# A change to a kernel

A Trainium2 kernel in raw Bass. Each change is traced through the code before it is run; then its result is given, and at the end why.

## The kernel

This version passes the check below. Parts that the changes do not touch are left out, as marked.

~~~python
from contextlib import ExitStack
import concourse.bass as bass
from concourse import mybir
F32 = mybir.dt.float32
BF16 = mybir.dt.bfloat16
I32 = mybir.dt.int32
ALU = mybir.AluOpType
ACT = mybir.ActivationFunctionType
AX_X = mybir.AxisListType.X
P = 128
EPS = 1e-5
TINY = 1e-20
TILES = 4
GROUP = TILES * P
U = 4
KEEP = 3
WIN = 64
BEYOND = 64
WIDE = 256
EARLY = 3
def gnn_kernel(nc, E, x, xt, src, dst, dst_rows, ea, W1, b1, g1, be1, W2, b2, g2, be2, Wl, bl, out):
    N, F = x.shape
    NG, FE = ea.shape[0], ea.shape[1] // 2
    H2 = W2.shape[1] // P
    NT = 25
    PN = N // NT
    NI = NG // U
    assert F == P and FE * 2 == P and NT * PN == N and NG == NI * U and H2 == 2
    assert (NG - 1) * GROUP < E <= NG * GROUP
    YROWS = 25 * P
    NB = (N + WIDE) // WIDE
    NAGG = NB * WIDE
    assert NAGG >= N + WIN and NI % 2 == 0
    CH = 4 * PN
    CHUNKS = [(c, min(CH, N - c)) for c in range(0, N, CH)]
    NC = len(CHUNKS)
    DVE_MEAN = 2
    DVE_RELU = 4
    BATCH = [(t, min(4, NT - t)) for t in range(0, NT, 4)]
    XLOADS = [BATCH[0:1], BATCH[1:2], BATCH[2:4], BATCH[4:]]
    YSAVES = [BATCH[0:2], BATCH[2:4], BATCH[4:6], BATCH[6:]]
    ytab = nc.dram_tensor("ytab", (YROWS, F), F32, kind="Internal").ap()
    h2x_dram = nc.dram_tensor("h2x_dram", (P, H2, N), F32, kind="Internal").ap()
    spill = nc.dram_tensor("spill", (NI, P, TILES * F), F32, kind="Internal").ap()
    rc_dram = nc.dram_tensor("rc_dram", (N,), F32, kind="Internal").ap()
    hot_dram = nc.dram_tensor("hot_dram", (NI, P, U * TILES * WIN), BF16, kind="Internal").ap()
    ctx = ExitStack()
    with ctx:
        def sb(name, shape, dt=F32):
            return ctx.enter_context(nc.sbuf_tensor(name, shape, dt))
        def pb(name, shape):
            return ctx.enter_context(nc.psum_tensor(name, shape, F32))
        def sem(name):
            return ctx.enter_context(nc.semaphore(name))
        GF = TILES * F
        res = sb("res", [P, NI * KEEP * GF])
        work = sb("work", [P, 6, GF])
        away = work[:, 0, :]
# ... lines 59 to 64 left out
        eat = work2
# ... lines 66 to 68 left out
        agg = sb("agg", [P, NAGG])
# ... lines 70 to 75 left out
        w1e = sb("w1e", [P, 2, F])
        iota = sb("iota", [P, WIN])
# ... lines 78 to 80 left out
        col = sb("col", [P, 24])
# ... lines 82 to 84 left out
        RCN = NI // 2 - 5
        XTP = NT // RCN
        RCP = 5
        RCW = N // RCP
        CUTS = [(0, PN // 16 * 16), (PN // 16 * 16, PN)]
        NODEIN = 16 * ((H2 + len(CUTS)) * (RCN + 1) + 3 + 3 * H2)
        TAB = 16 * (len(CUTS) * len(YSAVES) + 1)
# ... lines 92 to 95 left out
        at = NI * KEEP * GF
        def tail(n):
            nonlocal at
            at -= n
            return res[:, at:at + n]
        xt0 = tail(N)
        ysb = tail(NT * F)
        dsti = tail(TILES * NG)
        drow = tail(GROUP)
        drowb = tail(P)
# ... lines 106 to 111 left out
        def head(n):
            nonlocal near
            near += n
            return res[:, near - n:near]
# ... lines 116 to 133 left out
        XP = 10
        XW = XP * NT
        XN = PN // XP
        XLAST = (PN - XN * XP) * NT
        w2x = agg[:, 0:H2 * P]
        h2x = agg[:, 3 * GF:3 * GF + H2 * XW]
        xgt = [agg[:, (1 + k) * GF:(2 + k) * GF] for k in range(2)]
        assert H2 * XW <= 512 and XLAST and XN + 1 <= (NI * KEEP * GF - N) // (KEEP * GF) - 1
        psT = [pb(f"psT{i}", [P, 512]) for i in range(2)]
        psH = [pb(f"psH{i}", [P, GF]) for i in range(2)]
        psC = [pb(f"psC{i}", [P, GF]) for i in range(2)]
        psS = pb("psS", [P, 512])
        psX = pb("psX", [P, 512])
        psA = [psH[0], psH[1], psC[0], psC[1]]
        psP = [psH[0], psH[1], psT[0], psC[1]]
        negu = psX[:, 0:F].unsqueeze(1).broadcast_to([P, TILES, F])
        COLS = [(k, min(512, NAGG - k)) for k in range(0, NAGG, 512)]
        psK = [psT[1], psC[0], psH[0], psH[1]]
        assert NG <= P and WIN * U <= 512
        BANK = [psT[0], psT[1], psS] + psA
        s_x = [sem(f"x_loaded{k}") for k in range(len(XLOADS))]
# ... lines 155 to 157 left out
        s_src = sem("src_loaded")
# ... lines 159 to 163 left out
        s_rowf = sem("rows_as_float")
        s_rowt = sem("rows_turned")
        s_idx = sem("indices_ready")
        s_yps = sem("y_psum")
        s_ysb = sem("y_ready")
        s_zr = sem("zeros_ready")
        s_tab = sem("table_written")
# ... lines 171 to 174 left out
        prod_ready = sem("ea_product_ready")
        gathered = [sem(f"gathered{i}") for i in range(U)]
# ... lines 177 to 179 left out
        h_ready = sem("h_ready")
        sq_ready = sem("sq_ready")
        h_summed = sem("h_summed")
        sq_summed = sem("sq_summed")
        s_folded = sem("sums_folded")
        spilled = sem("spilled")
# ... lines 186 to 190 left out
        cnt_summed = sem("cnt_columns_summed")
# ... lines 192 to 241 left out
        s_out = sem("out_written")
        C_SUM, C_G, C_BE, C_B1, C_M, C_Q, C_V, C_SD, C_R, C_S, C_T, C_U, C_AG = range(13)
        k2 = col[:, 14:20]
        def c(i, n=1):
            return col[:, i:i + n]
        def resg(i, q):
            return res[:, bass.ds((i * KEEP + q) * GF, GF)]
        def slot(i, q):
            return resg(i, q) if q < KEEP else away
        def sq_fold(k):
            return sq[:, 0, k * F:(k + 1) * F]
        def tiles(g):
            return g.rearrange("p (j f) -> p j f", j=TILES)
        def first(i, q, back_by):
            return isinstance(i, int) and U * i + q < back_by
        def normalise(act, b, zv, zov):
            t0, n = BATCH[b]
            act.wait_ge(s_ln, b + 1)
            for t in range(t0, t0 + n):
                act.activation(zov[:, t, :], zv[:, t, :], ACT.Identity, bias=nm3[0:PN, t:t + 1],
                               scale=rs3[0:PN, t:t + 1]).then_inc(s_zo, 1)
        def counts_out(q):
            q.dma_start(cntc[0:PN, :], cnt[0:1, 0:N]).then_inc(s_cc, 16)
        def counts_to_dram(q):
            q.wait_ge(s_rc, 2)
            q.dma_start(rc_dram.rearrange("(p t) -> p t", t=NT), cntc[0:PN, :]).then_inc(s_rcd, 16)
        def counts_back(q, k):
            if k == 0:
                q.wait_ge(s_rcd, 16)
                q.wait_ge(agg_set, 2)
            cut = slice(k * RCW, (k + 1) * RCW)
            q.dma_start(cnt[:, cut], rc_dram[cut].partition_broadcast(P)).then_inc(s_rcb, 16)
        def invert_counts(dve):
            dve.wait_ge(s_cc, 16)
            dve.tensor_scalar(cntc[0:PN, :], cntc[0:PN, :], 1.0, None, ALU.max).then_inc(s_rc, 1)
            dve.wait_ge(s_rc, 1)
            dve.reciprocal(cntc[0:PN, :], cntc[0:PN, :]).then_inc(s_rc, 1)
# ... lines 279 to 324 left out
        def _(sp):
# ... lines 326 to 337 left out
            def load_ea(i, q):
                if not first(i, q, U):
                    sp.wait_ge(prod_ready, U * i + q - U + 1)
                sp.dma_start(eat[:, q, :], ea[bass.ds(i * U + q, 1), :, :].rearrange("g p e -> (g p) e")
                             ).then_inc(ea_loaded[q], 16)
# ... lines 343 to 347 left out
            for part in YSAVES:
                t, n = part[0][0], sum(w for _, w in part)
                done += len(part)
                sp.wait_ge(s_ysb, done)
                for a, b in CUTS:
                    sp.dma_start(yv[a:b, t:t + n, :], ysv[a:b, t:t + n, :]).then_inc(s_tab, 16)
            for k, v in enumerate((g2, be2, b2)):
                for h in range(H2):
                    sp.dma_start(k2[:, 2 * k + h:2 * k + h + 1],
                                 v[h * P:(h + 1) * P].rearrange("(p a) -> p a", a=1)).then_inc(s_nodein, 16)
            def place_counts(i):
                bases = [sp.value_load(basei[0:1, U * i + q:U * i + q + 1], min_val=0, max_val=N) for q in range(U)]
                sp.wait_ge(cnt_copied, i + 1)
                for q in range(U):
                    g = U * i + q
                    sp.dma_start(cnt[g:g + 1, bass.ds(bases[q], WIN)], cnts[:, q * WIN:(q + 1) * WIN]
                                 ).then_inc(cnt_placed, 16)
            sp.wait_ge(s_idx, 1)
            for i in range(1, NI):
                for q in range(U):
                    load_ea(i, q)
                place_counts(i - 1)
            place_counts(NI - 1)
            sp.wait_ge(spilled, 16 * NI)
            sp.wait_ge(hot_saved, 16 * NI)
            sp.wait_ge(s_folded, 3)
            wide = sp.value_load(rowi[0:1, 0:1], min_val=0, max_val=N)
            def load_hot(i, par):
                sp.dma_start((hotb, hotb2)[par][:, :, :].rearrange("p q w -> p (q w)"),
                             hot_dram[bass.ds(i, 1), :, :].rearrange("a p w -> (a p) w")
                             ).then_inc(hot_back[par], 16)
            def load_back(i):
                sp.wait_ge(m_ready, U * i + 1)
                sp.sem_inc(slot_passed, 1)
                sp.wait_ge(reload, 16 * (i + 1))
                sp.sem_inc(slot_passed, 1)
                sp.dma_start(resg(i, 0), spill[bass.ds(i + 1, 1), :, :].rearrange("a p f -> (a p) f")
                             ).then_inc(reload, 16)
            h2v = h2.rearrange("p (h t c) -> p h t c", h=H2, t=NT)
            xnv2 = xn[0:PN, :].rearrange("p (t f) -> p t f", t=NT)
            def load_nodes(k, half):
                for h in range(H2 if half == 0 else 0):
                    sp.dma_start(h2v[:, h, bass.ds(k * XTP, XTP), :],
                                 h2x_dram[:, h, bass.ds(k * XTP * PN, XTP * PN)].rearrange("p (t c) -> p t c", c=PN)
                                 ).then_inc(s_nodein, 16)
                if half == 1:
                    for a, b in CUTS:
                        sp.dma_start(xnv2[a:b, bass.ds(k * XTP, XTP), :],
                                     x[bass.ds(k * XTP * PN, XTP * PN), :].rearrange("(t p) f -> p t f", p=PN)[a:b]
                                     ).then_inc(s_nodein, 16)
            def load_rest():
                for h in range(H2):
                    sp.dma_start(h2v[:, h, RCN * XTP:NT, :],
                                 h2x_dram[:, h, RCN * XTP * PN:N].rearrange("p (t c) -> p t c", c=PN)
                                 ).then_inc(s_nodein, 16)
                for a, b in CUTS:
                    sp.dma_start(xnv2[a:b, RCN * XTP:NT, :],
                                 x[RCN * XTP * PN:N, :].rearrange("(t p) f -> p t f", p=PN)[a:b]).then_inc(s_nodein, 16)
            def load_weights():
                sp.dma_start(w2, W2[F:2 * F, :]).then_inc(s_nodein, 16)
                sp.dma_start(wl.rearrange("p (k c) -> p k c", k=H2), Wl.rearrange("(k p) c -> p k c", k=H2)
                             ).then_inc(s_nodein, 16)
                sp.dma_start(blr[0:PN, :], bl.partition_broadcast(PN)).then_inc(s_nodein, 16)
# ... lines 411 to 417 left out
                def load_step(i, par):
                    sp.wait_ge(hotf_ready, U * (i - 1))
                    sp.sem_inc(slot_passed, 1)
                    load_hot(i, par)
                    load_back(i - 1)
# ... lines 423 to 455 left out
            for b, (t, n) in enumerate(BATCH):
                sp.wait_ge(s_zo, t + n)
                for c0, c1 in CUTS:
                    sp.dma_start(ov[c0:c1, t:t + n, :], zov[c0:c1, t:t + n, :]).then_inc(s_out, 16)
            sp.wait_ge(s_out, 16 * len(CUTS) * len(BATCH))
        @block.gpsimd
        def _(pool):
            pool.memset(ident[:, :], 0.0).then_inc(s_pool, 1)
            pool.wait_ge(s_pool, 1)
            pool.affine_select(out=ident[:, :], in_=ident[:, :], compare_op=ALU.not_equal, fill=1.0, base=0,
                               pattern=[[-1, P]], channel_multiplier=1).then_inc(s_ident, 1)
            pool.memset(zeros, 0.0).then_inc(s_zr, 1)
            pool.iota(iota[:, :], [[1, WIN]], base=0, channel_multiplier=0,
                      allow_small_or_imprecise_dtypes=True)
            pool.memset(onesb[:, :], 1.0)
            pool.memset(onesf, 1.0).then_inc(s_onesf, 1)
            pool.memset(ones[:, :], 1.0)
            pool.memset(epsc[:, :], EPS)
            pool.drain().then_inc(s_set, 1)
            def gather_x(q):
                rows = slot(0, q)
                for j in range(TILES):
                    pool.indirect_dma_start(
                        rows[:, j * F:(j + 1) * F], None, x,
                        bass.IndirectOffsetOnAxis(ap=srci[:, j, q:q + 1], axis=0)
                    ).then_inc(x_gathered[q], 16)
            def gather(i, q):
                g = U * i + q
                if i >= 2:
                    pool.wait_ge(h_ready, g - U + 1)
                if q == KEEP and i:
                    pool.wait_ge(spilled, 16 * i)
                    pool.wait_ge(sq_ready, g - U + 1)
                    pool.wait_ge(h_summed, g - U + 1)
                if (i + 1) * KEEP * GF > NI * KEEP * GF - N and q == 0:
                    pool.wait_ge(x_ps, XN + 1)
                rows = res[:, (i * KEEP + q) * GF:(i * KEEP + q + 1) * GF] if q < KEEP else away
                for j in range(TILES):
                    pool.indirect_dma_start(
                        rows[:, j * F:(j + 1) * F], None, ytab,
                        bass.IndirectOffsetOnAxis(ap=srci[:, j, g:g + 1], axis=0)
                    ).then_inc(gathered[q], 16)
            pool.wait_ge(s_src, 16)
            for q in range(EARLY):
                if q == EARLY - 1:
                    pool.wait_ge(s_yps, len(BATCH))
                gather_x(q)
            pool.wait_ge(s_tab, TAB)
            pool.wait_ge(s_idx, 1)
            for i in range(NI):
                for q in range(EARLY if i == 0 else 0, U):
                    gather(i, q)
            def add_window(i, q):
                g = U * i + q
                base = nc.values_load(basei[0:1, bass.ds(g, 1)], engines=(mybir.EngineType.Pool,), min_val=0,
                                      max_val=N, skip_runtime_bounds_check_because="dst holds node numbers")
                pool.wait_ge(wsum_ready, g + 1)
                if not first(i, q, 1):
                    pool.wait_ge(agg_added, g)
                w = agg[:, bass.ds(base, WIN)]
                pool.tensor_tensor(w, w, wsum[:, q, :], ALU.add).then_inc(agg_added, 1)
# ... lines 517 to 534 left out
        def _(pe):
            pe.wait_ge(s_ident, 1)
            def spread_bases():
                pe.wait_ge(s_rowf, 2)
                pe.matmul(psT[0][:, 0:NG], drowb[0:NG, :], ident[0:NG, 0:NG], start=True, stop=True)
                pe.transpose(psT[1][0:1, 0:NG], rowst[0:NG, 2:3], ident[0:NG, 0:NG]).then_inc(s_rowt, 1)
            xtv = xt0.rearrange("f (t p) -> f t p", t=NT)
            LISTS = len(BATCH) - 1
            for b, (t0, n) in enumerate(BATCH):
                pe.wait_ge(s_x[next(k for k, part in enumerate(XLOADS) if BATCH[b] in part)], 16)
                if b == 0:
                    pe.wait_ge(s_wsgn, 1)
                if b == LISTS:
                    spread_bases()
                if b >= 2:
                    pe.wait_ge(s_ysb, b - 1)
                for t in range(n):
                    last = pe.matmul(psH[b % 2][0:PN, t * F:(t + 1) * F], xtv[:, t0 + t, :], w1x[:, :],
                                     start=True, stop=True)
                last.then_inc(s_yps, 1)
            pe.wait_ge(s_idx, 1)
            pe.wait_ge(s_set, 1)
            pe.wait_ge(s_wsgn, 2)
            def product(i, q):
                g = U * i + q
                pe.wait_ge(ea_loaded[q], 16 * (i + 1))
                if not first(i, q, U):
                    pe.wait_ge(h_ready, g - U + 1)
                for b in range(2):
                    last = pe.matmul(psP[q][:, b * 2 * F:(b + 1) * 2 * F], eat[:, q, b * P:(b + 1) * P],
                                     w1e[:, :, :].rearrange("p a f -> p (a f)"), start=True, stop=True)
                last.then_inc(prod_ready, 1)
            def turn_first(q):
                if q < EARLY:
                    pe.wait_ge(x_gathered[q], 64)
                    if q >= 2:
                        pe.wait_ge(xg_copied, q - 1)
                    for j in range(TILES):
                        last = pe.transpose(psC[q % 2][:, j * P:(j + 1) * P], slot(0, q)[:, j * F:(j + 1) * F],
                                            ident[:, :])
                    last.then_inc(xg_turned, 1)
            def product_first(q):
                pe.wait_ge(ea_loaded[q], 16)
                if q == 0:
                    pe.wait_ge(s_ysb, len(BATCH))
                if q == 2:
                    pe.wait_ge(s_idx, 1)
                for b in range(2):
                    last = pe.matmul(psP[q][:, b * 2 * F:(b + 1) * 2 * F], eat[:, q, b * P:(b + 1) * P],
                                     w1e[:, :, :].rearrange("p a f -> p (a f)"), start=(b == 0), stop=(q >= EARLY and b == 1))
                if q < EARLY:
                    pe.wait_ge(xg_copied, q + 1)
                    for j in range(TILES):
                        last = pe.matmul(psP[q][:, j * F:(j + 1) * F], xgt[q % 2][:, j * P:(j + 1) * P], w1x[:, :],
                                         start=False, stop=(j == TILES - 1))
                last.then_inc(prod_ready, 1)
            def counts(i):
                pe.wait_ge(hotb_ready, U * (i + 1))
                if not (isinstance(i, int) and i == 0):
                    pe.wait_ge(cnt_copied, i)
                for j in range(TILES):
                    last = pe.matmul(psC[0][:, 0:U * WIN].rearrange("p (q w) -> p q w", q=U), onesb[:, :],
                                     hotb[:, :, j * WIN:(j + 1) * WIN], start=(j == 0), stop=(j == TILES - 1))
                last.then_inc(cnt_ps, 1)
            def x_product(k, n):
                if not (isinstance(k, int) and k == 0):
                    pe.wait_ge(x_out, H2 * k)
                for h in range(H2):
                    last = pe.matmul(psT[1][:, h * XW:h * XW + n * NT].rearrange("o (p t) -> o p t", t=NT), w2x[:, h * P:(h + 1) * P],
                                     xtv[:, :, bass.ds(k * XP, n)].rearrange("f t p -> f p t"), start=True, stop=True)
                last.then_inc(x_ps, 1)
            def edge_step(i):
                for q in range(U):
                    product(i, q)
                counts(i)
            turn_first(0)
            for q in range(U):
                if q < U - 1:
                    turn_first(q + 1)
                product_first(q)
            counts(0)
            x_product(0, XP)
            edge_step(1)
            with pe.Fori(2, XN + 1) as i:
                x_product(i - 1, XP)
                edge_step(i)
            x_product(XN, PN - XN * XP)
            with pe.Fori(XN + 1, NI) as i:
                edge_step(i)
            pe.wait_ge(cnt_placed, 16 * NG)
            pe.wait_ge(s_onesf, 1)
            pe.wait_ge(x_out, H2 * (XN + 1))
            pe.wait_ge(h_ready, NG - 2)
            for n, (c0, cw) in enumerate(COLS):
                if n >= len(psK):
                    pe.wait_ge(cnt_whole, n - len(psK) + 1)
                pe.matmul(psK[n % len(psK)][:, 0:cw], onesf[0:NG, :], cnt[0:NG, c0:c0 + cw], start=True, stop=True
                          ).then_inc(cnt_summed, 1)
            for k in range(2):
                pe.wait_ge(s_folded, k + 1)
                last = pe.matmul(psT[0][:, k:k + 1], sq_fold(k), ones[:, :], start=True, stop=True)
            last.then_inc(s_folded, 1)
            pe.wait_ge(s_uin, 1)
            pe.matmul(psX[:, 0:F], onesf, work[:, 3, 0:F], start=True, stop=True).then_inc(s_ups, 1)
            wide = pe.value_load(rowi[0:1, 0:1], min_val=0, max_val=N)
            def window_sum(i, q):
                g = U * i + q
                pe.wait_ge(m_ready, g + 1)
                pe.wait_ge(hotf_ready, g + 1)
                if not first(i, q, 4):
                    pe.wait_ge(wsum_ready, g - 3)
                for j in range(TILES):
                    n = min(WIN + BEYOND, (TILES - j) * WIN)
                    last = pe.matmul(psA[q][:, 0:n], mx[:, q, j * F:(j + 1) * F], hotf[:, q, j * WIN:j * WIN + n],
                                     start=(j == 0), stop=(j == TILES - 1))
                last.then_inc(summed, 1)
# ... lines 651 to 688 left out
            def bias(b):
                for t in range(BATCH[b][1]):
                    pe.matmul(BANK[b][0:PN, t * F:(t + 1) * F], ident[0:PN, 0:PN], blr[0:PN, :], start=(t == 0),
                              stop=False)
# ... lines 693 to 697 left out
            for b, (t0, n) in enumerate(BATCH):
                pe.wait_ge(s_h2r, b + 1 if b < DVE_RELU else H2 * (b + 1) - DVE_RELU)
                pe.wait_ge(s_h2rd, min(b + 1, DVE_RELU))
                for t in range(n):
                    o = BANK[b][0:PN, t * F:(t + 1) * F]
                    for h in range(H2):
                        n0 = h * N + (t0 + t) * PN
                        last = pe.matmul(o, h2r[:, n0:n0 + PN], wl[:, h * F:(h + 1) * F], start=False,
                                         stop=(t == n - 1 and h == H2 - 1))
                last.then_inc(s_ops, 1)
                if 1 <= b < len(BATCH) - 3:
                    bias(b + 3)
        @block.scalar
        def _(act):
            act.dma_start(gbc, g1.partition_broadcast(P)).then_inc(s_w1x, 16)
            act.dma_start(srci[:, :, :], src).then_inc(s_src, 16)
            act.dma_start(w1x[:, :], W1[0:F, :]).then_inc(s_w1x, 16)
            act.dma_start(drow[0:NG, :].bitcast(I32), dst_rows).then_inc(s_rows, 16)
            act.dma_start(dsti.bitcast(I32).rearrange("p (j g) -> p j g", j=TILES), dst).then_inc(s_rows, 16)
            for b, (t, n) in enumerate(BATCH):
                act.wait_ge(s_yps, b + 1)
                act.activation(ysb[0:PN, t * F:(t + n) * F], psH[b % 2][0:PN, 0:n * F], ACT.Copy).then_inc(s_ysb, 1)
            def x_rows_out(q):
                act.wait_ge(xg_turned, q + 1)
                if q >= 2:
                    act.wait_ge(prod_ready, q - 1)
                act.activation(xgt[q % 2], psC[q % 2][:, :], ACT.Copy).then_inc(xg_copied, 1)
            def squares(i, q):
                g = U * i + q
                act.wait_ge(h_ready, g + 1)
                if q == KEEP:
                    act.dma_start(spill[bass.ds(i, 1), :, :].rearrange("a p f -> (a p) f"), away).then_inc(spilled, 16)
                elif q == KEEP - 1:
                    act.wait_ge(hotb_ready, U * i + U)
                    act.dma_start(hot_dram[bass.ds(i, 1), :, :].rearrange("a p w -> (a p) w"),
                                  hotb[:, :, :].rearrange("p q w -> p (q w)")).then_inc(hot_saved, 16)
                if not first(i, q, 2):
                    act.wait_ge(sq_summed, g - 1)
                act.activation(sq[:, q % 2, :], slot(i, q), ACT.Square).then_inc(sq_ready, 1)
            def x_product_out(k, n):
                act.wait_ge(x_ps, k + 1)
                if not (isinstance(k, int) and k == 0):
                    act.wait_ge(x_saved, 16 * k)
                for h in range(H2):
                    act.activation(h2x[:, h * XW:h * XW + n * NT], psT[1][:, h * XW:h * XW + n * NT], ACT.Copy).then_inc(x_out, 1)
                act.wait_ge(x_out, H2 * (k + 1))
                act.dma_start(h2x_dram[:, :, bass.ds(k * XW, n * NT)],
                              h2x.rearrange("p (h c) -> p h c", h=H2)[:, :, 0:n * NT]).then_inc(x_saved, 16)
            def counts_out_row(i):
                act.wait_ge(cnt_ps, i + 1)
                if not (isinstance(i, int) and i == 0):
                    act.wait_ge(cnt_placed, 16 * U * i)
                act.activation(cnts, psC[0][0:1, 0:U * WIN], ACT.Copy).then_inc(cnt_copied, 1)
            def whole_counts(n):
                c0, cw = COLS[n]
                act.wait_ge(cnt_summed, n + 1)
                act.activation(cnt[:, c0:c0 + cw], psK[n % len(psK)][:, 0:cw], ACT.Copy).then_inc(cnt_whole, 1)
            def edge_step(i, k=None, n=XP):
                for q in range(U):
                    if isinstance(i, int) and i == 0 and q + 1 < EARLY:
                        x_rows_out(q + 1)
                    squares(i, q)
                    if q == 0 and not (isinstance(i, int) and i == 0):
                        counts_out_row(i - 1)
                    if isinstance(i, int) and i == NI - 1 and q == 1:
                        counts_out_row(i)
                    if isinstance(i, int) and i == NI - 1 and q == 2:
                        for m in range(len(COLS)):
                            whole_counts(m)
                    if q == 0 and k is not None:
                        x_product_out(k, n)
            x_rows_out(0)
            edge_step(0)
            act.wait_ge(s_tab, TAB)
            edge_step(1, 0)
            with act.Fori(2, XN + 1) as i:
                edge_step(i, i - 1)
            edge_step(XN + 1, XN, PN - XN * XP)
            with act.Fori(XN + 2, NI - 1) as i:
                edge_step(i)
            edge_step(NI - 1)
            def mark_edgeless(half):
                if half == 0:
                    act.wait_ge(cnt_whole, len(COLS))
                    act.wait_ge(x_saved, 16 * (XN + 1))
                cut = slice(half * NAGG // 2, (half + 1) * NAGG // 2)
                act.activation(agg[:, cut], cnt[:, cut], ACT.Relu, bias=ones[:, :], scale=-1.0).then_inc(agg_set, 1)
            mark_edgeless(0)
            act.wait_ge(s_bn1, 4)
# ... lines 787 to 789 left out
            def hot_rows(i, q, par, uses):
                g = U * i + q
                if q == 0:
                    act.wait_ge(hot_back[par], 16 * uses)
                if not first(i, q, 4):
                    act.wait_ge(summed, g - 3)
                act.activation(hotf[:, q, :], (hotb, hotb2)[par][:, q, :], ACT.Copy).then_inc(hotf_ready, 1)
            def window_out(i, q):
                g = U * i + q
                act.wait_ge(summed, g + 1)
                if not first(i, q, 4):
                    act.wait_ge(agg_added, g - 3)
                act.activation(wsum[:, q, :], psA[q][:, 0:WIN], ACT.Copy).then_inc(wsum_ready, 1)
            def spread_step(i, par, uses):
                for q in range(U):
                    hot_rows(i, q, par, uses)
                    if q >= 2:
                        window_out(i, q - 2)
                    elif not (isinstance(i, int) and i == 0):
                        window_out(i - 1, q + 2)
# ... lines 810 to 833 left out
            def relu(n):
                c0, cw = CHUNKS[n]
                for h in range(H2 if n >= DVE_RELU else 1):
                    act.activation(h2r[:, h * N + c0:h * N + c0 + cw], h2[:, h * N + c0:h * N + c0 + cw], ACT.Relu,
                                   bias=colh[:, 12 + h:13 + h], scale=colh[:, 10 + h:11 + h]).then_inc(s_h2r, 1)
# ... lines 839 to 848 left out
        def _(dve):
            chain = [0]
            def link(ins):
                chain[0] += 1
                ins.then_inc(s_dv, 1)
                dve.wait_ge(s_dv, chain[0])
# ... lines 855 to 885 left out
            link(dve.tensor_copy(basei[0:1, :], psT[0][0:1, 0:NG]))
            dve.memset(col[:, C_M:C_M + 1], 0.0).then_inc(s_idx, 1)
            def onehot_b(i, q):
                g = U * i + q
                if q == 0 and not (isinstance(i, int) and i == 0):
                    dve.wait_ge(cnt_ps, i)
                    dve.wait_ge(hot_saved, 16 * i)
                dve.tensor_tensor(hotb[:, q, :].rearrange("p (j w) -> p j w", j=TILES),
                                  iota[:, :].unsqueeze(1).broadcast_to([P, TILES, WIN]),
                                  loc[:, :, bass.ds(g, 1)].broadcast_to([P, TILES, WIN]), ALU.is_equal).then_inc(hotb_ready, 1)
            def make_h(i, q):
                g = U * i + q
                dve.wait_ge(prod_ready, g + 1)
                if isinstance(i, int) and i == 0 and q < EARLY:
                    dve.tensor_copy(slot(i, q), psP[q][:, :]).then_inc(h_ready, 1)
                    return
                dve.wait_ge(gathered[q], 64 * i if q < EARLY else 64 * (i + 1))
                dve.tensor_tensor(slot(i, q), psP[q][:, :], slot(i, q), ALU.add).then_inc(h_ready, 1)
            def sum_h(i, q):
                g = U * i + q
                dve.wait_ge(h_ready, g + 1)
                if not first(i, q, 1):
                    dve.wait_ge(h_summed, g)
                dve.tensor_tensor(psS[:, :], slot(i, q), psS[:, :], ALU.add).then_inc(h_summed, 1)
            def sum_sq(i, q):
                g = U * i + q
                dve.wait_ge(sq_ready, g + 1)
                if not first(i, q, 1):
                    dve.wait_ge(sq_summed, g)
                dve.tensor_tensor(psX[:, :], sq[:, q % 2, :], psX[:, :], ALU.add).then_inc(sq_summed, 1)
            def fold(k, ps):
                dve.tensor_reduce(sq_fold(k), ps[:, :].rearrange("p (j f) -> p f j", j=TILES), AX_X, ALU.add
                                  ).then_inc(s_folded, 1)
            def edge_step(i):
                for q in range(U):
                    make_h(i, q)
                    if isinstance(i, int) and i == NI - 1:
                        for k in range(1, U if q == 0 else 0):
                            onehot_b(i, k)
                    elif q < U - 1:
                        onehot_b(i, q + 1)
                    else:
                        onehot_b(i + 1, 0)
                    sum_h(i, q)
                    if isinstance(i, int) and U * i + q == NG - 1:
                        dve.wait_ge(h_summed, NG)
                        dve.wait_ge(sq_summed, NG - 1)
                        fold(0, psS)
                    sum_sq(i, q)
            dve.wait_ge(s_set, 1)
            dve.wait_ge(s_idx, 1)
            onehot_b(0, 0)
            edge_step(0)
            with dve.Fori(1, NI - 1) as i:
                edge_step(i)
            edge_step(NI - 1)
            dve.wait_ge(sq_summed, NG)
            fold(1, psX)
            def bn(ins):
                bnc[0] += 1
                ins.then_inc(s_bn1, 1)
                dve.wait_ge(s_bn1, bnc[0])
# ... lines 948 to 963 left out
            def maxes(i, q):
                g = U * i + q
                if not first(i, q, 4):
                    dve.wait_ge(summed, g - 3)
                if q < KEEP:
                    hin = resg(i, q)
                else:
                    dve.wait_ge(reload, 16 * (i + 1))
                    hin = back if isinstance(i, int) and i == 0 else resg(i - 1, 0)
                dve.tensor_tensor(tiles(mx[:, q, :]), tiles(hin), negu, ALU.max).then_inc(m_ready, 1)
            def sum_step(i):
                for q in range(U):
                    maxes(i, q)
# ... lines 977 to 1012 left out
            def b2n(ins):
                bn2[0] += 1
                ins.then_inc(s_bn2, 1)
                dve.wait_ge(s_bn2, bn2[0])
# ... lines 1017 to 1045 left out
            def out_relu(b):
                t0, n = BATCH[b]
                dve.wait_ge(s_ops, b + 1)
                dve.scalar_tensor_tensor(out=z[0:PN, t0 * F:(t0 + n) * F], in0=BANK[b][0:PN, 0:n * F], scalar=0.0,
                                         in1=xn[0:PN, t0 * F:(t0 + n) * F], op0=ALU.max, op1=ALU.add).then_inc(s_z, 1)
            def row_stats(b):
                t0, n = BATCH[b]
                dve.wait_ge(s_z, b + 1)
                for t in range(t0, t0 + n):
                    ins = dve.bn_stats(b3[:, t, :], zv[:, t, :])
                ins.then_inc(s_rst, 1)
            def join_stats(b):
                t0, n = BATCH[b]
                dve.wait_ge(s_rst, b + 1)
                for t in range(t0, t0 + n):
                    ins = dve.bn_aggr(m3[:, t, :], b3[:, t, :])
                ins.then_inc(s_rag, 1)
            def rstd(b):
                t0, n = BATCH[b]
                dve.wait_ge(s_sqrt3, b + 1)
                dve.reciprocal(rs3[0:PN, t0:t0 + n], rs3[0:PN, t0:t0 + n]).then_inc(s_rs, 1)
            def shift(b):
                t0, n = BATCH[b]
                dve.wait_ge(s_rs, b + 1)
                dve.scalar_tensor_tensor(out=nm3[0:PN, t0:t0 + n], in0=m3[:, t0:t0 + n, 0], scalar=-1.0,
                                         in1=rs3[0:PN, t0:t0 + n], op0=ALU.mult, op1=ALU.mult).then_inc(s_ln, 1)
            NBT = len(BATCH)
# ... lines 1073 to 1079 left out
_INS = ['x', 'src', 'dst', 'edge_attr_64', 'L0_gnn_W1', 'L0_gnn_b1', 'L0_gnn_g1', 'L0_gnn_be1', 'L0_gnn_W2',
        'L0_gnn_b2', 'L0_gnn_g2', 'L0_gnn_be2', 'L0_gnn_Wl', 'L0_gnn_bl']
def kernel(**inputs):
# ... lines 1083 to 1088 left out
    x, src, dst, ea = (given[name] for name in _INS[:4])
    N, F = x.shape
    E, FE = ea.shape
    NT = 25
    NG = -(-E // GROUP)
    def whole_groups(a, fill):
        return np.concatenate([a, np.full((NG * GROUP - E,) + a.shape[1:], fill, a.dtype)])
    src, dst, ea = whole_groups(src, N), whole_groups(dst, N), whole_groups(ea, 0)
    laid = {
        'x': x,
        'x_turned': x.reshape(N // NT, NT, F).transpose(2, 1, 0),
        'src': src.reshape(NG, P, TILES).transpose(1, 2, 0),
        'dst': dst.reshape(NG, P, TILES).transpose(1, 2, 0),
        'dst_rows': dst.reshape(NG, GROUP),
        'edge_attr': ea.reshape(NG, P, 2, 2, FE).transpose(0, 3, 4, 2, 1).reshape(NG, 2 * FE, 2 * P),
    }
    laid.update((name, given[name]) for name in _INS[4:])
    for name, a in laid.items():
        a = np.ascontiguousarray(a)
        arrays[f"in_{name}"] = a
        args.append(nc.dram_tensor(f"in_{name}", a.shape, mybir.dt.from_np(a.dtype), kind="ExternalInput").ap())
    shape = inputs['x'].shape
    args.append(nc.dram_tensor("out_dram", shape, F32, kind="ExternalOutput").ap())
# ... lines 1112 to 1115 left out
~~~

## The check

Each version is built for the chip and then run in the instruction-level simulator with its race detector on. The run must end, and the outputs must be finite and agree with the reference within bounds. A version can fail by a data race, a semaphore race, a deadlock, NaN or inf, wrong values, a read of memory that it has not written, or a refusal by the build. The simulator fills memory that was never written with NaN and refuses most reads of bytes that still belong to an earlier tile.

## Change 1, to the kernel above

~~~diff
--- before.py
+++ after.py
@@ -17,8 +17,12 @@
 WIN = 64
 BEYOND = 64
 WIDE = 256
+PE_FROM, PE_TO = 1, 19
+PE_TILES = 2
+PORTIONS = [(0, 7), (7, 14), (14, 20), (20, 25)]
+T3 = 20
 EARLY = 3
-def gnn_kernel(nc, E, x, xt, src, dst, dst_rows, ea, W1, b1, g1, be1, W2, b2, g2, be2, Wl, bl, out):
+def gnn_kernel(nc, E, x, xt, src, src_rows, dst, dst_rows, ea, W1, b1, g1, be1, W2, b2, g2, be2, Wl, bl, out):
     N, F = x.shape
     NG, FE = ea.shape[0], ea.shape[1] // 2
     H2 = W2.shape[1] // P
@@ -99,6 +103,11 @@
             at -= n
             return res[:, at:at + n]
         xt0 = tail(N)
+        ypart = tail(3 * NT * F // 2).bitcast(BF16).rearrange("p (k t f) -> p k t f", k=3, t=NT)
+        srcb = tail(PE_TILES * P).bitcast(I32)
+        srcd = tail(PE_TILES * P // 2).bitcast(BF16)
+        hot3 = tail((NT - T3) * PE_TILES * P // 2).bitcast(BF16).rearrange("p (t e) -> p t e", t=NT - T3)
+        assert at >= (PE_TO + 1) * KEEP * GF
         ysb = tail(NT * F)
         dsti = tail(TILES * NG)
         drow = tail(GROUP)
@@ -136,7 +145,11 @@
         XN = PN // XP
         XLAST = (PN - XN * XP) * NT
         w2x = agg[:, 0:H2 * P]
-        h2x = agg[:, 3 * GF:3 * GF + H2 * XW]
+        h2x = agg[:, H2 * P:H2 * P + H2 * XW]
+        hot012 = agg[:, NAGG - T3 * PE_TILES * P // 2:NAGG].bitcast(BF16).rearrange("p (t e) -> p t e", t=T3)
+        assert H2 * P + H2 * XW <= NAGG - T3 * PE_TILES * P // 2 and PORTIONS[-1] == (T3, NT) and len(PORTIONS) == U
+        def node_hot(t):
+            return hot012[0:PN, t, :] if t < T3 else hot3[0:PN, t - T3, :]
         xgt = [agg[:, (1 + k) * GF:(2 + k) * GF] for k in range(2)]
         assert H2 * XW <= 512 and XLAST and XN + 1 <= (NI * KEEP * GF - N) // (KEEP * GF) - 1
         psT = [pb(f"psT{i}", [P, 512]) for i in range(2)]
@@ -145,7 +158,8 @@
         psS = pb("psS", [P, 512])
         psX = pb("psX", [P, 512])
         psA = [psH[0], psH[1], psC[0], psC[1]]
-        psP = [psH[0], psH[1], psT[0], psC[1]]
+        psP = [psH[0], psH[1], psH[0], psH[1]]
+        psG = psT[0][:, 0:PE_TILES * F]
         negu = psX[:, 0:F].unsqueeze(1).broadcast_to([P, TILES, F])
         COLS = [(k, min(512, NAGG - k)) for k in range(0, NAGG, 512)]
         psK = [psT[1], psC[0], psH[0], psH[1]]
@@ -164,6 +178,13 @@
         s_rowf = sem("rows_as_float")
         s_rowt = sem("rows_turned")
         s_idx = sem("indices_ready")
+        s_yhi = sem("y_high_part")
+        s_ylow = sem("y_low_parts")
+        src_loaded = sem("src_spread_loaded")
+        src_down = sem("src_less_partition")
+        nodes_hot = sem("node_onehots_ready")
+        nodes_used = sem("node_onehots_used")
+        rows_out = sem("taken_rows_copied")
         s_yps = sem("y_psum")
         s_ysb = sem("y_ready")
         s_zr = sem("zeros_ready")
@@ -242,6 +263,7 @@
         s_out = sem("out_written")
         C_SUM, C_G, C_BE, C_B1, C_M, C_Q, C_V, C_SD, C_R, C_S, C_T, C_U, C_AG = range(13)
         k2 = col[:, 14:20]
+        down = col[:, 20:21]
         def c(i, n=1):
             return col[:, i:i + n]
         def resg(i, q):
@@ -252,6 +274,12 @@
             return sq[:, 0, k * F:(k + 1) * F]
         def tiles(g):
             return g.rearrange("p (j f) -> p j f", j=TILES)
+        def gathers_in(i, taken):
+            if taken:
+                return 16 * (TILES - PE_TILES) * (i + 1) + 16 * PE_TILES * PE_FROM
+            if isinstance(i, int) and i < PE_FROM:
+                return 16 * TILES * (i + 1)
+            return 16 * TILES * (i + 1) - 16 * PE_TILES * (PE_TO - PE_FROM)
         def first(i, q, back_by):
             return isinstance(i, int) and U * i + q < back_by
         def normalise(act, b, zv, zov):
@@ -362,10 +390,18 @@
                     g = U * i + q
                     sp.dma_start(cnt[g:g + 1, bass.ds(bases[q], WIN)], cnts[:, q * WIN:(q + 1) * WIN]
                                  ).then_inc(cnt_placed, 16)
+            def load_src(i):
+                if i > PE_FROM:
+                    sp.wait_ge(src_down, i - PE_FROM)
+                sp.dma_start(srcb, src_rows[i * U + U - 1, GROUP - PE_TILES * P:GROUP].partition_broadcast(P)
+                             ).then_inc(src_loaded, 16)
+            load_src(PE_FROM)
             sp.wait_ge(s_idx, 1)
             for i in range(1, NI):
                 for q in range(U):
                     load_ea(i, q)
+                    if q == 1 and PE_FROM <= i < PE_TO - 1:
+                        load_src(i + 1)
                 place_counts(i - 1)
             place_counts(NI - 1)
             sp.wait_ge(spilled, 16 * NI)
@@ -471,6 +507,7 @@
             pool.memset(onesf, 1.0).then_inc(s_onesf, 1)
             pool.memset(ones[:, :], 1.0)
             pool.memset(epsc[:, :], EPS)
+            pool.iota(down, [[0, 1]], base=0, channel_multiplier=-NT, allow_small_or_imprecise_dtypes=True)
             pool.drain().then_inc(s_set, 1)
             def gather_x(q):
                 rows = slot(0, q)
@@ -490,7 +527,7 @@
                 if (i + 1) * KEEP * GF > NI * KEEP * GF - N and q == 0:
                     pool.wait_ge(x_ps, XN + 1)
                 rows = res[:, (i * KEEP + q) * GF:(i * KEEP + q + 1) * GF] if q < KEEP else away
-                for j in range(TILES):
+                for j in range(TILES - PE_TILES if q == U - 1 and PE_FROM <= i < PE_TO else TILES):
                     pool.indirect_dma_start(
                         rows[:, j * F:(j + 1) * F], None, ytab,
                         bass.IndirectOffsetOnAxis(ap=srci[:, j, g:g + 1], axis=0)
@@ -555,14 +592,29 @@
             pe.wait_ge(s_idx, 1)
             pe.wait_ge(s_set, 1)
             pe.wait_ge(s_wsgn, 2)
-            def product(i, q):
+            def take_rows(i, q):
+                n = U * (i - PE_FROM) + q
+                if q == 0:
+                    pe.wait_ge(rows_out, i - PE_FROM + 1)
+                pe.wait_ge(nodes_hot, n + 1)
+                for t in range(*PORTIONS[q]):
+                    for a in range(PE_TILES):
+                        for k in range(3):
+                            last = pe.matmul(psG[:, a * F:(a + 1) * F], node_hot(t)[:, a * P:(a + 1) * P],
+                                             ypart[0:PN, k, t, :], start=(t == 0 and a == 0 and k == 0), stop=False)
+                last.then_inc(nodes_used, 1)
+            def product(i, q, taking):
                 g = U * i + q
+                onto_rows = taking and q == U - 1
+                if onto_rows:
+                    take_rows(i, q)
                 pe.wait_ge(ea_loaded[q], 16 * (i + 1))
-                if not first(i, q, U):
-                    pe.wait_ge(h_ready, g - U + 1)
+                if not first(i, q, 2):
+                    pe.wait_ge(h_ready, g - 1)
                 for b in range(2):
-                    last = pe.matmul(psP[q][:, b * 2 * F:(b + 1) * 2 * F], eat[:, q, b * P:(b + 1) * P],
-                                     w1e[:, :, :].rearrange("p a f -> p (a f)"), start=True, stop=True)
+                    last = pe.matmul(psG if onto_rows and b else psP[q][:, b * 2 * F:(b + 1) * 2 * F],
+                              eat[:, q, b * P:(b + 1) * P], w1e[:, :, :].rearrange("p a f -> p (a f)"),
+                              start=not (onto_rows and b), stop=True)
                 last.then_inc(prod_ready, 1)
             def turn_first(q):
                 if q < EARLY:
@@ -577,8 +629,8 @@
                 pe.wait_ge(ea_loaded[q], 16)
                 if q == 0:
                     pe.wait_ge(s_ysb, len(BATCH))
-                if q == 2:
-                    pe.wait_ge(s_idx, 1)
+                if q >= 2:
+                    pe.wait_ge(h_ready, q - 1)
                 for b in range(2):
                     last = pe.matmul(psP[q][:, b * 2 * F:(b + 1) * 2 * F], eat[:, q, b * P:(b + 1) * P],
                                      w1e[:, :, :].rearrange("p a f -> p (a f)"), start=(b == 0), stop=(q >= EARLY and b == 1))
@@ -603,24 +655,30 @@
                     last = pe.matmul(psT[1][:, h * XW:h * XW + n * NT].rearrange("o (p t) -> o p t", t=NT), w2x[:, h * P:(h + 1) * P],
                                      xtv[:, :, bass.ds(k * XP, n)].rearrange("f t p -> f p t"), start=True, stop=True)
                 last.then_inc(x_ps, 1)
-            def edge_step(i):
+            def edge_step(i, taking):
                 for q in range(U):
-                    product(i, q)
+                    product(i, q, taking)
+                    if taking and q < U - 1:
+                        take_rows(i, q)
                 counts(i)
+            pe.sem_inc(nodes_used, U)
             turn_first(0)
             for q in range(U):
                 if q < U - 1:
                     turn_first(q + 1)
                 product_first(q)
             counts(0)
+            pe.wait_ge(s_ylow, 2)
             x_product(0, XP)
-            edge_step(1)
+            edge_step(1, True)
             with pe.Fori(2, XN + 1) as i:
                 x_product(i - 1, XP)
-                edge_step(i)
+                edge_step(i, True)
             x_product(XN, PN - XN * XP)
-            with pe.Fori(XN + 1, NI) as i:
-                edge_step(i)
+            with pe.Fori(XN + 1, PE_TO) as i:
+                edge_step(i, True)
+            with pe.Fori(PE_TO, NI) as i:
+                edge_step(i, False)
             pe.wait_ge(cnt_placed, 16 * NG)
             pe.wait_ge(s_onesf, 1)
             pe.wait_ge(x_out, H2 * (XN + 1))
@@ -717,6 +775,9 @@
             for b, (t, n) in enumerate(BATCH):
                 act.wait_ge(s_yps, b + 1)
                 act.activation(ysb[0:PN, t * F:(t + n) * F], psH[b % 2][0:PN, 0:n * F], ACT.Copy).then_inc(s_ysb, 1)
+            act.wait_ge(s_ysb, len(BATCH))
+            act.activation(ypart[0:PN, 0, :, :].rearrange("p t f -> p (t f)"), ysb[0:PN, :], ACT.Copy
+                           ).then_inc(s_yhi, 1)
             def x_rows_out(q):
                 act.wait_ge(xg_turned, q + 1)
                 if q >= 2:
@@ -752,11 +813,29 @@
                 c0, cw = COLS[n]
                 act.wait_ge(cnt_summed, n + 1)
                 act.activation(cnt[:, c0:c0 + cw], psK[n % len(psK)][:, 0:cw], ACT.Copy).then_inc(cnt_whole, 1)
-            def edge_step(i, k=None, n=XP):
+            def less_partition(i):
+                act.wait_ge(src_loaded, 16 * (i - PE_FROM + 1))
+                if not (isinstance(i, int) and i == PE_FROM):
+                    act.wait_ge(nodes_hot, U * (i - PE_FROM))
+                act.activation(srcd, srcb, ACT.Identity, bias=down).then_inc(src_down, 1)
+            def rows_taken(i):
+                act.wait_ge(prod_ready, U * (i + 1))
+                act.wait_ge(spilled, 16 * i)
+                act.wait_ge(h_summed, U * i)
+                act.activation(away[:, GF - PE_TILES * F:GF], psG, ACT.Copy).then_inc(rows_out, 1)
+            def edge_step(i, taken, spread, k=None, n=XP):
                 for q in range(U):
+                    if taken and q == U - 1:
+                        rows_taken(i)
                     if isinstance(i, int) and i == 0 and q + 1 < EARLY:
                         x_rows_out(q + 1)
+                    if isinstance(i, int) and U * i + q == 1:
+                        act.wait_ge(s_ylow, 1)
+                        act.activation(ypart[0:PN, 1, :, :].rearrange("p t f -> p (t f)"), ysb[0:PN, :], ACT.Copy
+                                       ).then_inc(s_yhi, 1)
                     squares(i, q)
+                    if q == 1 and spread:
+                        less_partition(i + 1)
                     if q == 0 and not (isinstance(i, int) and i == 0):
                         counts_out_row(i - 1)
                     if isinstance(i, int) and i == NI - 1 and q == 1:
@@ -767,15 +846,19 @@
                     if q == 0 and k is not None:
                         x_product_out(k, n)
             x_rows_out(0)
-            edge_step(0)
+            act.sem_inc(rows_out, 1)
+            edge_step(0, False, True)
             act.wait_ge(s_tab, TAB)
-            edge_step(1, 0)
+            edge_step(1, True, True, 0)
             with act.Fori(2, XN + 1) as i:
-                edge_step(i, i - 1)
-            edge_step(XN + 1, XN, PN - XN * XP)
-            with act.Fori(XN + 2, NI - 1) as i:
-                edge_step(i)
-            edge_step(NI - 1)
+                edge_step(i, True, True, i - 1)
+            edge_step(XN + 1, True, True, XN, PN - XN * XP)
+            with act.Fori(XN + 2, PE_TO - 1) as i:
+                edge_step(i, True, True)
+            edge_step(PE_TO - 1, True, False)
+            with act.Fori(PE_TO, NI - 1) as i:
+                edge_step(i, False, False)
+            edge_step(NI - 1, False, False)
             def mark_edgeless(half):
                 if half == 0:
                     act.wait_ge(cnt_whole, len(COLS))
@@ -893,14 +976,26 @@
                 dve.tensor_tensor(hotb[:, q, :].rearrange("p (j w) -> p j w", j=TILES),
                                   iota[:, :].unsqueeze(1).broadcast_to([P, TILES, WIN]),
                                   loc[:, :, bass.ds(g, 1)].broadcast_to([P, TILES, WIN]), ALU.is_equal).then_inc(hotb_ready, 1)
-            def make_h(i, q):
+            def make_h(i, q, taken):
                 g = U * i + q
+                n = (TILES - PE_TILES if taken and q == U - 1 else TILES) * F
                 dve.wait_ge(prod_ready, g + 1)
                 if isinstance(i, int) and i == 0 and q < EARLY:
                     dve.tensor_copy(slot(i, q), psP[q][:, :]).then_inc(h_ready, 1)
                     return
-                dve.wait_ge(gathered[q], 64 * i if q < EARLY else 64 * (i + 1))
-                dve.tensor_tensor(slot(i, q), psP[q][:, :], slot(i, q), ALU.add).then_inc(h_ready, 1)
+                dve.wait_ge(gathered[q], 64 * i if q < EARLY else gathers_in(i, taken))
+                if n < GF:
+                    dve.wait_ge(rows_out, i - PE_FROM + 2)
+                dve.tensor_tensor(slot(i, q)[:, 0:n], psP[q][:, 0:n], slot(i, q)[:, 0:n], ALU.add
+                                  ).then_inc(h_ready, 1)
+            def node_onehots(i, q):
+                n = U * (i - PE_FROM) + q
+                if q == 0:
+                    dve.wait_ge(src_down, i - PE_FROM + 1)
+                dve.wait_ge(nodes_used, n + 1)
+                for t in range(*PORTIONS[q]):
+                    last = dve.tensor_scalar(node_hot(t), srcd[0:PN, :], float(t), None, ALU.is_equal)
+                last.then_inc(nodes_hot, 1)
             def sum_h(i, q):
                 g = U * i + q
                 dve.wait_ge(h_ready, g + 1)
@@ -916,9 +1011,22 @@
             def fold(k, ps):
                 dve.tensor_reduce(sq_fold(k), ps[:, :].rearrange("p (j f) -> p f j", j=TILES), AX_X, ALU.add
                                   ).then_inc(s_folded, 1)
-            def edge_step(i):
+            def low_part(k):
+                dve.wait_ge(s_yhi, k + 1)
+                if k == 0:
+                    dve.wait_ge(s_tab, TAB)
+                dve.tensor_tensor((ysb[0:PN, :], ypart[0:PN, 2, :, :].rearrange("p t f -> p (t f)"))[k],
+                                  ysb[0:PN, :], ypart[0:PN, k, :, :].rearrange("p t f -> p (t f)"),
+                                  ALU.subtract).then_inc(s_ylow, 1)
+            def edge_step(i, taken, taking_on):
                 for q in range(U):
-                    make_h(i, q)
+                    make_h(i, q, taken)
+                    if isinstance(i, int) and U * i + q == 1:
+                        low_part(1)
+                    if taken and q < 2:
+                        node_onehots(i, q + 2)
+                    elif taking_on and q >= 2:
+                        node_onehots(i + 1, q - 2)
                     if isinstance(i, int) and i == NI - 1:
                         for k in range(1, U if q == 0 else 0):
                             onehot_b(i, k)
@@ -935,10 +1043,14 @@
             dve.wait_ge(s_set, 1)
             dve.wait_ge(s_idx, 1)
             onehot_b(0, 0)
-            edge_step(0)
-            with dve.Fori(1, NI - 1) as i:
-                edge_step(i)
-            edge_step(NI - 1)
+            low_part(0)
+            edge_step(0, False, True)
+            with dve.Fori(PE_FROM, PE_TO - 1) as i:
+                edge_step(i, True, True)
+            edge_step(PE_TO - 1, True, False)
+            with dve.Fori(PE_TO, NI - 1) as i:
+                edge_step(i, False, False)
+            edge_step(NI - 1, False, False)
             dve.wait_ge(sq_summed, NG)
             fold(1, psX)
             def bn(ins):
@@ -1098,6 +1210,7 @@
         'x': x,
         'x_turned': x.reshape(N // NT, NT, F).transpose(2, 1, 0),
         'src': src.reshape(NG, P, TILES).transpose(1, 2, 0),
+        'src_rows': src.reshape(NG, P, TILES).transpose(0, 2, 1).reshape(NG, GROUP),
         'dst': dst.reshape(NG, P, TILES).transpose(1, 2, 0),
         'dst_rows': dst.reshape(NG, GROUP),
         'edge_attr': ea.reshape(NG, P, 2, 2, FE).transpose(0, 3, 4, 2, 1).reshape(NG, 2 * FE, 2 * P),
~~~

### Trace

1. The diff, in order.
- Constants `PE_FROM, PE_TO = 1, 19`, `PE_TILES`, `PORTIONS`, `T3`; new argument `src_rows`.
- `res` tail: `ypart`, `srcb`, `srcd`, `hot3`, with an assert on `at`.
- `agg`: `h2x` moves to column 256; `hot012` takes the last 2560 columns.
- PSUM: `psP` becomes `[psH[0], psH[1], psH[0], psH[1]]`; `psG` is half of `psT[0]`.
- Seven semaphores; `down = col[:, 20:21]`; `gathers_in`.
- SP: `load_src`. Pool: `down` iota, only two gathers for q=3 in steps 1..18.
- PE: `take_rows`, new `product` waits, changed `product_first` waits, `sem_inc(nodes_used, U)`, split loops.
- ACT: bf16 parts of y, `less_partition`, `rows_taken`, split loops.
- DVE: `make_h` on half width, `node_onehots`, `low_part`, split loops.
- Host: `src_rows` laid out tile-major.

2. Space. The numbers N and NG are not printed; N=3125, NI=26 satisfy every printed assert and serve as the example. `at` after `hot3` is 39936-3125-4800-256-128-640 = 30987, against 20*1536 = 30720, so slots 0..19 are clear. `gather(20,0)` waits `h_ready` 77, which follows step 18 entirely, so the last reads of `ypart` and `hot3` precede it. In `agg`, 256+500 = 756 against 3328-2560 = 768. `hot012` overlaps `xgt`; its first writer, `node_onehots(1,0)`, follows `make_h(0,2)`, which waited `prod_ready` 3, after the last read of `xgt`. Other early uses of `agg` and `col[:, 20]` lie in left-out lines.

3. Arithmetic of the taken rows. `srcd = src - 25p`; equality with t in 0..24 on partition p picks node 25p+t, the order of `x_turned`. The padding source N=3125 needs p=125 beyond `0:PN`, so it gives zero, as the table's zero row presumably does. Values that bf16 rounds are 257 and above, never confused with 0..24. Three bf16 parts keep y close to fp32. Tiles 2 and 3 are columns 256..511 of `src_rows`, and b=1 of the product covers the same two.

4. Are the accumulate bits in `psG` right? Only the first matmul (t=0, a=0, k=0) has `start`. The Trainium skill's PSUM page says that clears the bits for the whole bank over the quadrants written; a=1 then overwrites its own columns first and adds afterwards. The b=1 product with `start=False` adds. x_product is in `psT[1]`, another bank. Sound.

5. Parts of y. ACT writes part 0 (`s_yhi` 1). `low_part(0)` waits that and `s_tab` TAB before overwriting `ysb`, so the saves have finished. ACT writes part 1 after `s_ylow` 1, before `squares(0,1)`; `low_part(1)` follows `make_h(0,1)` and waits `s_yhi` 2. ACT's earlier `x_rows_out(2)` needs only turn 3 and `prod_ready` 1, both available. PE waits `s_ylow` 2 before step 1. No cycle.

6. One-hot handshake. `nodes_used` starts at 4. `node_onehots(1,0)` waits 1; (2,0) has n=4 and waits 5, met by `take_rows(1,0)`. At i=18, q=3, n=71 waits 72 = 4+68, which is `take_rows(17,3)`. `less_partition(i+1)` waits `nodes_hot` 4i, reached by DVE at (i,1), while `squares(i,1)` precedes it on ACT. SP's `load_src(i+1)` waits `src_down` i, produced in step i-1. All advance.

7. `rows_out`. Initial 1; `take_rows(1,0)` waits 1, `rows_taken(1)` makes 2, `make_h(1,3)` waits 2. At i=18 `make_h` waits 19, and 1+18 = 19. `rows_taken` writes half of `away` after `spilled` 16i and `h_summed` 4i; ACT's own earlier square of `away` is ordered through `sq_ready`, `sum_sq(i-1,3)` and later `h_ready`. The increments stay distinct for each wait.

8. Gather counts for q=3: i=1 taken, 64+32 = 96 = 32*2+32. At i=19: 64+18*32+64 = 704, and 64*20-576 = 704. They agree.

9. New `psP` mapping in the loops. Groups g and g-2 share a bank. `product` waits `h_ready` g-1, so groups 0..g-2 are consumed. `product_first(2)` waits 1, `product_first(3)` waits 2. The removed `s_idx` wait guarded `psT[0]`; its new first writer comes after PE's general `s_idx` wait. Within the loops it closes.

10. Who else uses `psH` after the loops? `psK = [psT[1], psC[0], psH[0], psH[1]]` is unchanged, and PE writes it under the unchanged `pe.wait_ge(h_ready, NG - 2)`. That wait covers groups 0..NG-3. Before, the last users of `psH[0]` and `psH[1]` were groups NG-4 and NG-3, so it sufficed. Now group NG-2 (q=2) sits in `psH[0]` and group NG-1 (q=3) in `psH[1]`.

11. Does another wait order the column sums n=2 and n=3 after those reads? `cnt_placed` 16*NG needs `cnt_copied` NI, from `counts_out_row(NI-1)`, issued on ACT at q==1, after `squares(NI-1,1)`: only `h_ready` NG-2 again. `hotb_ready` is complete at q==0 of the last DVE step, since k runs 1..3 there. `x_out` belongs to steps long past, `s_onesf` to the start. `cnt_whole` is awaited only from n=4. `product(NI-1,3)` waits `h_ready` NG-2. Nothing reaches `make_h(NI-1,2)` or `make_h(NI-1,3)`.

12. So PE's matmul n=2 writes `psH[0]` while DVE's `make_h(NI-1,2)` may still be reading it, and n=3 writes `psH[1]` against `make_h(NI-1,3)`, a full 512-column read. The PSUM page makes TensorE write against VectorE read in one bank a collision needing a semaphore. The DMA delay before `cnt_placed` may make the real overlap rare, but it is not an order.

13. Weighing. The handshakes, spaces and arithmetic hold on the printed lines. The fault is the stale `h_ready` threshold after the bank remap, present on every schedule as a missing order; wrong counts or messages would follow only if timing lost it. The race detector is expected to report it first.

Verdict before the run: it fails with a data race (chance of passing: 6 in 100).

### Result

The version failed with a data race.

~~~text
PsumBankConflict: PSUM bank conflict (core 0): PE WRITE(psH0) and the earlier DVE READ(psH0) both use PSUM bank 2, partitions 0-31, and nothing orders them: the earlier instruction is DVE instruction #890 and engine PE is only synchronized with DVE instructions through #887.
Prior Instruction I-6057 : DVE TensorTensor wait:S[gathered2]>=1600 out=[dt.float32@res_set+39424:[[39936, 128], [1, 512]]] in=[dt.float32@psH0_set:[[512, 128], [1, 512]], dt.float32@res_set+39424:[[39936, 128], [1, 512]]] op=AluOpType.add  update:S[h_ready]++1
Current Instruction I-4679 :  PE Matmult out=[dt.float32@psH0_set:[[512, 128], [1, 512]]] in=[dt.float32@cnt_set+1024:[[3328, 104], [1, 512]], dt.float32@work_set+1664:[[3072, 104], [1, 128]]] start_tensor_calc=True stop_tensor_calc=True tile_size=(128, 128) tile_position=(0, 0)  update:S[cnt_columns_summed]++1
~~~

## Trying a fix

Steps 10 to 12 found it. `cnt_set+1024` is column sum n=2 into `psH0`; DVE #890, with `gathered2>=1600`, is `make_h(25, 2)`. PE has synchronized only through #887. A repair must cover groups NG-2 and NG-1, the latter for n=3 on `psH[1]`: `h_ready` NG.

~~~diff
--- before.py
+++ after.py
@@ -683,5 +683,5 @@
             pe.wait_ge(s_onesf, 1)
             pe.wait_ge(x_out, H2 * (XN + 1))
-            pe.wait_ge(h_ready, NG - 2)
+            pe.wait_ge(h_ready, NG)
             for n, (c0, cw) in enumerate(COLS):
                 if n >= len(psK):
~~~

`h_ready` NG follows both last reads of `psH`, so n=2 and n=3 are ordered. The risk is a cycle: ACT waits for the sums in `whole_counts` before `squares(NI-1, 3)`. DVE reaches `make_h(NI-1, 3)` needing only `sq_ready` NG-1, which ACT's `squares(NI-1, 2)` gives earlier, and the last gather needs only group NG-5. No cycle results. A later fault in left-out lines, such as a use of `col[:, 20]`, remains possible. Chance of passing: 88 in 100.

The patched version passed the check.

The run confirms the raised wait and shows no cycle; the patched version was not run on a chip. The patch cures the race but holds n=0 to n=2 for more groups than they need; `h_ready` NG-1 before n=2 and NG before n=3 would suffice. "needing only `sq_ready` NG-1" is too narrow: `make_h(NI-1, 3)` also waits for `prod_ready` NG, which depends on no later ACT step.

## Why change 1 failed

The rule is the detector's, and the PSUM page of the Trainium skill agrees: two engines on one bank and quadrant need an order. In the first kernel q=2 used `psT[0]` and q=3 `psC[1]`, so the old threshold covered every `psH` group.

By the same page a chip raises `PSUM_COLLISION` and can return wrong data if the accesses overlap; whether they would there was not run.

The trace in hindsight. The forecast of the trace was right, by the real cause. Steps 10 and 11 decided it: the stale threshold after the remap, then a search of the other waits that found none reaching group NG-2. The n=3 pair in `psH[1]` against the last group is the same missing order, shown by the code but not reported; the patched version orders it too.

The example of step 2, NG = 104 and NI = 26, is confirmed by the printed shapes (104 partitions, 39936 = 26*1536); N=3125 is only consistent with them. Step 2 left early uses of `agg` and `col[:, 20]` to unprinted lines, and step 3 guessed at the zero row. The patched version's pass supports both in the simulator. Step 3's "257 and above" holds only for magnitudes: `src - 25p` can be negative, and bf16 rounds values below -256 too, but a rounded negative value equals no t in 0..24 either.

To carry over. When a change moves tiles to other PSUM banks, recount for each later writer of those banks which group was the last to use them, and whether the unchanged semaphore threshold still covers that group's read.
